# A change to a kernel

A Trainium2 kernel in raw Bass. Each change is traced through the code before it is run; then its result is given, and at the end why.

## The inputs

From the reference program:

~~~python
kernel_name = 'mk_cond_resid_d4_seqx_r4_4f458f'
~~~

The reference program's inputs, by name, type and shape:

~~~text
x: float32 [2, 1024, 256]
condB_zX: float32 [2]
condB_zY: float32 [2]
condB_zR: float32 [2]
itok_B_0_2: int32 [2]
itok_B_0_15: int32 [2]
fside_Bx8_0: float32 [2, 8]
condB_sharedgateprob: float32 [2]
L1_cond_W1: float32 [256, 64]
L1_cond_b1: float32 [64]
L1_cond_v: float32 [64]
L2_cond_fc1_w: float32 [1024, 256]
L2_cond_fc1_b: float32 [1024]
L2_cond_fc2_w: float32 [192, 1024]
L2_cond_fc2_b: float32 [192]
L2_cond_experts_w: float32 [16, 64, 1024]
L2_cond_experts_b: float32 [16, 64]
L3_cond_Wg: float32 [8, 256, 1024]
L3_cond_Wu: float32 [8, 256, 1024]
L3_cond_Wd: float32 [8, 1024, 256]
L3_cond_Sg: float32 [256, 1024]
L3_cond_Su: float32 [256, 1024]
L3_cond_Sd: float32 [1024, 256]
~~~

## The kernel

This version passes the check below. Parts that the changes do not touch are left out, as marked.

~~~python
import math
# ... lines 2 to 8 stand in the diff
    i32 = mybir.dt.int32
    ALU = mybir.AluOpType
# ... lines 11 to 18 stand in the diff
    NT = T // TB
    NTB = S // TB
    A = w1.shape[1]
    F = fc1_b.shape[0] * fc1_b.shape[1]
    FC = F // P
    KC = S // P
# ... lines 25 to 31 stand in the diff
    GROUP = 32
# ... lines 33 to 39 stand in the diff
            return ctx.enter_context(nc.sbuf_tensor(name, shape, dt))
        def sem(name):
            return ctx.enter_context(nc.semaphore(name))
        xT = sb("xT", [P, DC, T])
        sc_in = sb("sc_in", [P, scalars.shape[0]])
        ids = sb("ids", [1, B], i32)
        c0 = sb("c0", [P, B])
        neg_zr = sb("neg_zr", [P, B])
        one_less_sg = sb("one_less_sg", [P, B])
        gate = sb("gate", [P, E, NT])
        fc1_bias = sb("fc1_bias", [P, FC])
# ... lines 51 to 60 stand in the diff
        start = -(-nc.sbuf_base // 64) * 64
        sb("arena", [P, (END + 64) // 4])
        def place(name, offset, shape, dt=f32):
            return nc.alloc_sbuf_tensor_at(name, shape, dt, offset=start + offset)
        RAWS, RT, WT, XT = 4, 10, 9, 7
        raw = place("raw", RAW, [P, FCW])
# ... lines 67 to 72 stand in the diff
        h_hi = place("h_hi", FCH + 4 * KB, [P, RING, TB], f32r)
        h_lo = place("h_lo", FCH + 12 * KB, [P, RING, TB], f32r)
        top = [EARLY]
        def early(name, shape, dt=f32):
            offset = top[0]
            top[0] += -(-4 * math.prod(shape[1:]) // 32) * 32
            assert top[0] <= FCH
            return place(name, offset, shape, dt)
        x_nb = early("x_nb", [P, DC, S])
        x_up = early("x_up", [P, B, DC, S])
        x_dn = early("x_dn", [P, B, DC, S])
# ... lines 84 to 90 stand in the diff
        own_chunk = early("own_chunk", [P, KC])
        spots = early("spots", [P, PARTS, TILES, KC])
        low_part = early("low_part", [P, PARTS - 1])
        type_i = early("type_i", [P, B], i32)
        type_f = early("type_f", [P, B])
        sel = early("sel", [P, 3, B])
        w1_sb = early("w1_sb", [P, DC, A])
        b1_sb = early("b1_sb", [2 * A, 1])
# ... lines 99 to 118 left out
        ctx_parts = place("ctx_parts", FREE, [P, B, D], f32r)
        x_tok = x_up[:, :, :, :].rearrange("p b c (h s) -> p b (c h) s", s=D)
        HALF = TB // 2
        attn = x_dn[:, 0, 0, 0:TB].rearrange("p (h s) -> p h s", h=NTB)
        LAYER_BANK = [0, 4]
        SCORE_BANKS = [[2, 3], [4, 5]]
        COL_BANKS = [0, 1]
        CTX_BANK = [3, 7]
        attn_1 = x_dn[:, 1, 0, 0:TB]
        sides = [slice(0, A), slice(A, 2 * A)]
# ... lines 129 to 152 left out
        ps = ctx.enter_context(nc.psum_tensor("ps", [P, 8, TB], f32))
        FC_OUT = 2
        ACC = 0
        BANK_A, BANK_E, BANK_B = 4, 5, 6
        NEAR_BANK = 2
        TOK_BANK = [[6, 6], [6, 6]]
        SUM_BANK = [2, 6]
        WIDE = TB // KC
# ... lines 161 to 166 stand in the diff
        types_done = sem("types_done")
        near_ps = sem("near_ps")
        scal_in = sem("scal_in")
        types_in = sem("types_in")
        ids_in = sem("ids_in")
        w1_in = sem("w1_in")
        bias_in = sem("bias_in")
        x_in = [[sem(f"x_in{b}_{h}") for h in range(NTB)] for b in range(B)]
# ... lines 175 to 179 left out
        fc_in = sem("fc_in")
# ... lines 181 to 183 left out
        pool_step = sem("pool_step")
        poly_done = sem("poly_done")
# ... lines 186 to 218 left out
        fc_split = sem("fc_split")
# ... lines 220 to 222 left out
        down_done = sem("down_done")
# ... lines 224 to 259 left out
        ZX, ZY, ZR, SG, GP = 0, B, 2 * B, 3 * B, 4 * B
        CUTS = [(0, TB + 8), (TB + 8, S)]
# ... lines 262 to 265 left out
        GROUPS = ROUNDS * FC
        def earlier(e, i, by):
# ... lines 268 to 304 stand in the diff
            def piece_load(e, k):
                src = moe_w[e, k, :, :] if isinstance(e, int) else \
                    moe_w[ds(e, 1), k, :, :].rearrange("e p w -> (e p) w")
                sp.dma_start(piece[:, k % RAWS, 0:S1, :], src.rearrange("p (t m) -> p t m", m=P)) \
                  .then_inc(piece_in[k % RAWS], 16)
            sp.wait_ge(fc_split, FCW // LOW)
            for k in range(FC):
                if k >= RAWS:
                    sp.wait_ge(wlo_done, k - RAWS + 1)
                piece_load(0, k)
            with sp.Fori(1, E) as e:
                for k in range(FC):
                    sp.wait_ge(wlo_done, e * FC + k - RAWS + 1)
# ... lines 318 to 320 left out
            for n, (r, h, c) in enumerate(order):
                t = 2 * r + h
                if n == len(order) - 1:
                    sp.wait_ge(last_added, 1)
                else:
                    sp.wait_ge(acc_read, (E - 1) * ROUNDS * 4 + n + 1)
                sp.dma_start(out.rearrange("(c p) t -> p c t", p=P)[:, c, t * TB:(t + 1) * TB],
                             xT[:, c, t * TB:(t + 1) * TB]).then_inc(stored, 16)
            sp.wait_ge(stored, 16 * NT * DC)
        @block.gpsimd
        def _(pool):
            nc.gpsimd.memset(ident[:, :], 0.0).then_inc(pool_step, 1)
            nc.gpsimd.memset(beside[:, :, :], 0.0).then_inc(pool_step, 1)
            pool.wait_ge(pool_step, 2)
            def fill_where(tile, compare, fill, pattern, row, base=0):
                return nc.gpsimd.affine_select(out=tile, in_=tile, compare_op=compare, fill=fill, base=base,
# ... lines 337 to 351 stand in the diff
            fill_where(masks[0], ALU.is_ge, NEG, [[-1, P]], 1)
            fill_where(masks[1], ALU.is_ge, NEG, [[1, P]], -1)
            fill_where(masks[2], ALU.not_equal, NEG, [[-1, P]], 1)
            fill_where(flags[0], ALU.is_gt, NEG, [[1, KC], [-1, KC]], 0)
            fill_where(flags[1], ALU.is_gt, NEG, [[-1, KC], [1, KC]], 0)
            fill_where(flags[2], ALU.not_equal, NEG, [[1, KC], [-1, KC]], 0)
            for part in range(PARTS):
                fill_where(spots[:, part], ALU.not_equal, (1.0, -1.0, -1.0)[part], [[-GROUP, TILES], [-1, KC]], 1,
                           -KC * part).then_inc(spots_done, 1)
            nc.gpsimd.iota(counts[0], [[P, KC]], base=1, channel_multiplier=1, allow_small_or_imprecise_dtypes=True)
            nc.gpsimd.iota(counts[1], [[-P, KC]], base=S, channel_multiplier=-1, allow_small_or_imprecise_dtypes=True)
            nc.gpsimd.memset(counts[2], float(S - 1)).then_inc(consts_done, 1)
            pool_steps = [6]
            def link(ins):
                pool_steps[0] += 1
                ins.then_inc(pool_step, 1)
                pool.wait_ge(pool_step, pool_steps[0])
            pool.wait_ge(types_in, 16)
            link(nc.gpsimd.tensor_copy(type_f[:, :], type_i[:, :]))
            for i in range(2):
                link(nc.gpsimd.tensor_scalar(sel[:, i, :], type_f[:, :], float(i), None, ALU.is_equal))
            link(nc.gpsimd.tensor_tensor(sel[:, 2, :], sel[:, 0, :], sel[:, 1, :], ALU.add))
            nc.gpsimd.tensor_scalar(sel[:, 2, :], sel[:, 2, :], -1.0, 1.0, ALU.mult, ALU.add).then_inc(types_done, 1)
            pool.wait_ge(w1_in, 80)
# ... lines 376 to 385 stand in the diff
            nc.gpsimd.tensor_tensor(xs, xs, p5_copy[:, :], ALU.add).then_inc(last_added, 1)
        @block.scalar
        def _(act):
            act.dma_start(sc_in[:, :], scalars.partition_broadcast(P)).then_inc(scal_in, 16)
# ... lines 390 to 399 stand in the diff
                                     bias=b1_sb[:, 0:1]).then_inc(attn_done, 1)
            def score_layers():
                act.wait_ge(attn_ps, 2 * NTB)
                nc.scalar.activation(attn_1, ps[:, 4, :], ACT.Tanh, bias=b1_sb[:, 0:1]).then_inc(attn_done, 1)
            def tokens_out(b, r):
                act.wait_ge(tok_ps, 2 * b + r + 1)
                if b > 0:
                    act.wait_ge(x1_done, NTB * (b + 1))
                nc.scalar.activation(x_tok[:, b, r * KC // 2:(r + 1) * KC // 2, :].rearrange("p k d -> p (k d)"),
                                     ps[:, TOK_BANK[b][r]:TOK_BANK[b][r] + 2, :].rearrange("p n t -> p (n t)"),
                                     ACT.Copy).then_inc(tok_done, 1)
# ... lines 411 to 417 left out
            def inner_exps(h):
                act.wait_ge(probs_asked, h + 1)
                part = probs[:, 1, h * KC // NTB:(h + 1) * KC // NTB]
                nc.scalar.activation(part, part, ACT.Exp).then_inc(probs_done, 1)
# ... lines 422 to 429 left out
            def context_out(b):
                act.wait_ge(ctx_ps, b + 1)
                nc.scalar.activation(ctx_parts[:, b, :], ps[:, CTX_BANK[b], 0:D], ACT.Copy).then_inc(ctx_hi_done, 1)
            def transposed_out(b, h):
                act.wait_ge(probst_ps, NTB * b + h + 1)
                nc.scalar.activation(probs_t[:, b, h * KC // NTB:(h + 1) * KC // NTB, :].rearrange("p k l -> p (k l)"),
                                     ps[:, 4 * b + h, :], ACT.Copy).then_inc(probst_done, 1)
            def fc_weights(first, last):
                for i in range(first, last):
                    nc.scalar.activation(fcw_hi[:, i * FCP:(i + 1) * FCP], raw[:, i * FCP:(i + 1) * FCP],
                                         ACT.Copy).then_inc(fc_hi_split, 1)
            def x2_high(tb):
                for c in range(DC):
                    act.wait_ge(x2_summed, DC * tb + c + 1)
                    nc.scalar.activation(x2_hi[:, tb, c, :], xT[:, c, tb * TB:(tb + 1) * TB],
                                         ACT.Copy).then_inc(x2_hi_done, 1)
            def piece_high(e, k, after_round=True):
# ... lines 447 to 450 left out
                nc.scalar.activation(w_hi[k][:, :, :], piece[:, k % RAWS, A11:RT, :], ACT.Copy).then_inc(whi_done, 1)
            def tokens_high(p, i):
                if i < T4:
                    h, c = ((0, 0), (0, 1), (1, 1))[i]
                    tb = 2 * p + h
                    act.wait_ge(fc_summed, DC * tb + c + 1)
                    src = xT[:, c, tb * TB:(tb + 1) * TB]
                else:
                    act.wait_ge(xsum_done, 4 * p + 4)
                    src = x_sum[:, i - T4, :]
                nc.scalar.activation(xc_hi[p][i][:, :], src, ACT.Copy).then_inc(xhi_done, 1)
# ... lines 462 to 473 stand in the diff
            score_layer(0)
            tokens_out(0, 0)
            score_layer(1)
            chunk_exponentials(0)
            chunk_exponentials(1)
# ... lines 479 to 485 stand in the diff
            transposed_out(0, 1)
            fc_weights(3, 4)
            nc.scalar.activation(table_probe[:, :], b1_sb[0:A, :], ACT.Gelu)
            x2_high(0)
# ... lines 490 to 499 stand in the diff
                       (2, 3): [lambda: piece_high(0, 1, False)],
                       (2, 5): [lambda: piece_high(0, 2, False)],
                       (2, 6): [lambda: piece_high(0, 3, False)],
                       (3, 1): [lambda: piece_high(0, 4, False), lambda: tokens_high(0, B21),
                                lambda: tokens_high(0, B22)],
                       (3, 0): [lambda: tokens_high(0, B11)],
# ... lines 506 to 512 stand in the diff
                    act.wait_ge(fc_up, n + 1)
                    act.wait_ge(fc_h_ready, n + 1)
                    nc.scalar.activation(stage[:, n % PAIR, :], ps[:, n % PAIR, :], ACT.Gelu,
                                         bias=fc1_bias[:, k:k + 1]).then_inc(gelu_done, 1)
                    act.wait_ge(down_done, n + 1)
                    act.wait_ge(gelu_done, PAIR + n + 1)
                    nc.scalar.activation(h_hi[:, k % RING, :], stage[:, n % PAIR, :], ACT.Copy).then_inc(fc_hi_done, 1)
# ... lines 520 to 523 left out
            def seed(e, i):
# ... lines 525 to 528 left out
                nc.scalar.activation(ps[:, BANK_B + i % 2, :], ps[:, BANK_A, :], ACT.Copy).then_inc(seeded, 1)
            def p5_out(e, i):
# ... lines 531 to 534 left out
                nc.scalar.activation(p5_copy[:, :], ps[:, BANK_E, :], ACT.Copy).then_inc(p5_copied, 1)
# ... lines 536 to 589 left out
            nc.scalar.activation(p5_copy[:, :], ps[:, ACC + 2 * DC - 1, :], ACT.Copy,
                                 scale=gate[:, E - 1, NT - 1:NT]).then_inc(last_scaled, 1)
        @block.vector
        def _(dve):
            steps = [0]
            def link(ins):
                steps[0] += 1
                ins.then_inc(dve_step, 1)
                dve.wait_ge(dve_step, steps[0])
            def wide(ap, axis, shape):
                return ap.unsqueeze(axis).to_broadcast(shape)
# ... lines 601 to 606 stand in the diff
            nc.vector.memset(outer_w[:, :, :], 0.0).then_inc(cleared, 1)
            nc.vector.memset(exp_wide[:, :, :, :, :], 0.0).then_inc(cleared, 1)
            dve.wait_ge(scal_in, 16)
            link(nc.vector.tensor_tensor(c0[:, :], sc_in[:, ZX:ZX + B], sc_in[:, ZY:ZY + B], ALU.add))
            link(nc.vector.tensor_scalar(c0[:, :], c0[:, :], -2.0, 1.0, ALU.mult, ALU.add))
            link(nc.vector.tensor_tensor(c0[:, :], c0[:, :], sc_in[:, ZR:ZR + B], ALU.add))
            nc.vector.tensor_scalar(neg_zr[:, :], sc_in[:, ZR:ZR + B], -1.0, None, ALU.mult).then_inc(coef_done, 1)
# ... lines 614 to 623 left out
            def stencil_square(b, h):
                s0, s1 = cut(b, h)
                part = poly[:, b, :, s0:s1]
                dve.wait_ge(poly_done, NTB * b + h + 1)
                link(nc.vector.tensor_tensor(part, part, xT[:, :, b * S + s0:b * S + s1], ALU.mult))
            def stencil_tokens(b, h):
                s0, s1 = h * TB, (h + 1) * TB
                xb = xT[:, :, b * S:(b + 1) * S]
                dve.wait_ge(x_in[b][h], 16)
# ... lines 633 to 639 left out
                s0, s1 = max(s0, 1), min(s1, S - 1)
                link(nc.vector.tensor_tensor(x_nb[:, :, s0:s1], xb[:, :, s0 - 1:s1 - 1], xb[:, :, s0 + 1:s1 + 1],
                                             ALU.add))
            def stencil_rows(b, h):
                s0, s1 = CUTS[h]
                part = poly[:, b, :, s0:s1]
                dve.wait_ge(rows_summed, 16)
                link(nc.vector.scalar_tensor_tensor(part, x_up[:, b, :, s0:s1], sc_in[:, ZX + b:ZX + b + 1], part,
# ... lines 648 to 656 stand in the diff
                    dve.wait_ge(consts_done, 1)
                link(nc.vector.tensor_scalar(blend[:, b, :], blend_src[:, 0, :], sel[:, 0, b:b + 1], None, ALU.mult))
                for i in (1, 2):
                    link(nc.vector.scalar_tensor_tensor(blend[:, b, :], blend_src[:, i, :], sel[:, i, b:b + 1],
                                                        blend[:, b, :], ALU.mult, ALU.add))
            def fc_low(first, last):
                for i in LOWS[first:last]:
                    dve.wait_ge(fc_hi_split, i // 2 + 1)
# ... lines 665 to 670 stand in the diff
                    edge, inner = ((0, 1), (S - 1, S - 2))[h]
                    link(nc.vector.tensor_scalar(x_nb[:, :, edge:edge + 1],
                                                 xT[:, :, b * S + inner:b * S + inner + 1], 2.0, None, ALU.mult))
                s0, s1 = h * TB, (h + 1) * TB
                nc.vector.scalar_tensor_tensor(xT[:, :, b * S + s0:b * S + s1], x_nb[:, :, s0:s1],
                                               sc_in[:, ZY + b:ZY + b + 1], poly[:, b, :, s0:s1],
                                               ALU.mult, ALU.add).then_inc(x1_done, 1)
# ... lines 678 to 691 left out
            def masked_scores(b, h):
                dve.wait_ge(scores_ps, NTB * b + h + 1)
# ... lines 694 to 696 left out
            def chunk_maxima(b, h):
                dve.wait_ge(scores_ps, NTB * b + h + 1)
# ... lines 699 to 724 left out
            def diagonal(h):
                part = x_nb[:, h, 0:TB].rearrange("p (k l) -> p k l", l=P)
# ... lines 727 to 772 left out
            def own_scaling(b, h):
                scale = own_recip[:, half(h)] if b == 0 else recip[:, b, half(h)]
                nc.vector.tensor_tensor(probs[:, b, half(h)], probs[:, b, half(h)],
                                        wide(scale, 2, [P, KC // NTB, P]), ALU.mult) \
                  .then_inc(probs_scaled, 1)
            def outer_scaling(b):
                shape = [P, TILES, PARTS, KC]
# ... lines 780 to 789 left out
            def ctx_low(b):
                dve.wait_ge(ctx_hi_done, b + 1)
                dve.wait_ge(masked_parts, 2)
                nc.vector.scalar_tensor_tensor(ctx_parts[:, b, :], ps[:, CTX_BANK[b], 0:D], low_part[:, 1:2],
                                               ctx_parts[:, b, :].bitcast(f32), ALU.mult,
                                               ALU.subtract).then_inc(ctx_done, 1)
# ... lines 796 to 801 left out
            def outer_spread(b, h):
                shape = [P, KC // NTB, P]
# ... lines 804 to 813 left out
            def x2_low(tb):
                for c in range(DC):
                    dve.wait_ge(x2_hi_done, DC * tb + c + 1)
                    nc.vector.tensor_tensor(x2_lo[:, tb, c, :], xT[:, c, tb * TB:(tb + 1) * TB],
                                            x2_hi[:, tb, c, :].bitcast(f32), ALU.subtract).then_inc(x2_done, 1)
            def piece_sums(e, k):
# ... lines 820 to 822 left out
                nc.vector.tensor_tensor(w[S1], w[A21], w[A22], ALU.add).then_inc(wsum_done, 1)
                nc.vector.tensor_tensor(w[S3], w[A11], w[A21], ALU.subtract).then_inc(wsum_done, 1)
                dve.wait_ge(wsum_done, done + 1)
                nc.vector.tensor_tensor(w[S2], w[S1], w[A11], ALU.subtract).then_inc(wsum_done, 1)
                dve.wait_ge(wsum_done, done + 3)
                nc.vector.tensor_tensor(w[S4], w[A12], w[S2], ALU.subtract).then_inc(wsum_done, 1)
            def piece_low(e, k):
                dve.wait_ge(whi_done, e * FC + k + 1)
                nc.vector.tensor_tensor(w_lo[k][:, :, :], piece[:, k % RAWS, A11:RT, :],
                                        w_hi[k][:, :, :].bitcast(f32), ALU.subtract).then_inc(wlo_done, 1)
            def token_block(p, h, c):
                return xT[:, c, (2 * p + h) * TB:(2 * p + h + 1) * TB]
            def token_sums(p, first):
                t4, t1, t2, t3 = (x_sum[:, i, :] for i in range(4))
                b11, b21, b12, b22 = (token_block(p, h, c) for h in range(2) for c in range(2))
                if first:
                    dve.wait_ge(fc_summed, DC * (2 * p + 2))
                    nc.vector.tensor_tensor(t1, b12, b11, ALU.subtract).then_inc(xsum_done, 1)
                    nc.vector.tensor_tensor(t3, b22, b12, ALU.subtract).then_inc(xsum_done, 1)
                else:
                    dve.wait_ge(xsum_done, 4 * p + 1)
                    nc.vector.tensor_tensor(t2, b22, t1, ALU.subtract).then_inc(xsum_done, 1)
                    dve.wait_ge(xsum_done, 4 * p + 3)
                    nc.vector.tensor_tensor(t4, b21, t2, ALU.subtract).then_inc(xsum_done, 1)
            def tokens_low(p, i):
                dve.wait_ge(xhi_done, XT * p + i + 1)
                src = token_block(p, *((0, 0), (0, 1), (1, 1))[i]) if i < T4 else x_sum[:, i - T4, :]
                nc.vector.tensor_tensor(xc_lo[p][i][:, :], src, xc_hi[p][i][:, :].bitcast(f32),
# ... lines 851 to 860 stand in the diff
            masked_scores(0, 0)
            inner_maxima(0, 0)
# ... lines 863 to 884 left out
            between = {(0, 0): [lambda: fc_low(5, 6), lambda: stencil_square(1, 0)],
# ... lines 886 to 894 left out
                       (1, 1): [lambda: outer_exponents(1), lambda: inner_exponents(1, 0),
                                lambda: inner_exponents(1, 1)],
# ... lines 897 to 906 stand in the diff
                     (2, 1): [lambda: piece_sums(0, 1)],
                     (2, 2): [lambda: piece_low(0, 0)],
# ... lines 909 to 920 left out
            def gate1_seed(e, i):
# ... lines 922 to 924 left out
                nc.vector.tensor_tensor(ps[:, BANK_E, :], ps[:, BANK_B + i % 2, :], p5_copy[:, :],
                                        ALU.add).then_inc(g1_seeded, 1)
            for tb in range(NT):
                b = tb // NTB
                for k in range(FC):
                    n = FC * tb + k
                    dve.wait_ge(fc_hi_done, n + 1)
                    nc.vector.tensor_tensor(h_lo[:, k % RING, :], stage[:, n % PAIR, :],
                                            h_hi[:, k % RING, :].bitcast(f32), ALU.subtract).then_inc(fc_h_ready, 1)
# ... lines 934 to 939 left out
                dve.wait_ge(down_done, RING + FC * (tb + 1))
# ... lines 941 to 1021 left out
        def _(pe):
            def mm(out_ap, lhsT, rhs, first, last, shared=False):
                return nc.tensor.matmul(out_ap, lhsT, rhs, start=first, stop=last, skip_group_check=shared)
            def score_layer(h):
                pe.wait_ge(x1_done, h + 1)
                for c in range(DC):
                    chunks = xT[:, c, h * TB:(h + 1) * TB].rearrange("p (j i l) -> p i j l", i=2, l=P)
                    for i, side in enumerate(sides):
                        last = mm(ps[side, LAYER_BANK[h], 0:HALF].rearrange("p (j l) -> p j l", l=P), w1_sb[:, c, :],
                                  chunks[:, i], c == 0, c == DC - 1, True)
                last.then_inc(attn_ps, 1)
            def score_layers():
                pe.wait_ge(x1_done, 2 * NTB)
                for c in range(DC):
                    for h in range(NTB):
                        last = mm(ps[sides[h], 4, :], w1_sb[:, c, :], xT[:, c, S + h * TB:S + (h + 1) * TB],
# ... lines 1038 to 1040 left out
            def to_tokens(b, r):
                if r == 1 and TOK_BANK[b][1] == TOK_BANK[b][0]:
                    pe.wait_ge(tok_done, 2 * b + 1)
                for k in range(KC // 2):
                    for c in range(DC):
                        at = k * D + c * P
                        s0 = b * S + (r * KC // 2 + k) * P
                        last = nc.tensor.transpose(ps[:, TOK_BANK[b][r] + at // TB, at % TB:at % TB + P],
                                                   xT[:, c, s0:s0 + P], ident[:, :])
                last.then_inc(tok_ps, 1)
            def scores(b, h):
                if b == 0:
                    pe.wait_ge(attn_done, h + 1)
                    for i, side in enumerate(sides):
                        last = mm(ps[:, SCORE_BANKS[h][i], 0:HALF], v_wide[side, :], attn[side, h, :], True, True)
# ... lines 1056 to 1059 left out
            def score_columns(b, h):
                for j in range(HALF // P):
                    for i, side in enumerate(sides):
                        m = h * HALF // P + j
                        last = mm(ps[:, COL_BANKS[i], m * WIDE:(m + 1) * WIDE], attn[side, h, j * P:(j + 1) * P],
                                  v_wide[side, 0:WIDE], True, True)
                last.then_inc(cols_ps, 1)
            def outer_sums(b):
# ... lines 1068 to 1070 left out
                mm(ps[:, SUM_BANK[b], SUMS], ones[:, :], exp_wide[:, b, :, 0, :], True, True).then_inc(outer_ps, 1)
                for c in range(KC):
# ... lines 1073 to 1075 left out
                    last = mm(ps[tile, CTX_BANK[b], 0:D], exp_wide[:, b, c].rearrange("p g k -> p (g k)"),
                              x_tok[:, b, c, :], c < TILES, c >= TILES, True)
                last.then_inc(ctx_ps, 1)
# ... lines 1079 to 1081 left out
            def weights_transposed(b, h):
                pe.wait_ge(probs_scaled, NTB * b + h + 1)
                for i in range(KC // NTB):
                    last = nc.tensor.transpose(ps[:, 4 * b + h, i * P:(i + 1) * P],
                                               probs[:, b, h * KC // NTB + i, :], ident[:, :])
                last.then_inc(probst_ps, 1)
            def pooled(b, h):
                pe.wait_ge(probst_done, NTB * b + h + 1)
# ... lines 1090 to 1098 left out
                pe.wait_ge(outert_done, NTB * b + h + 1)
# ... lines 1100 to 1105 left out
                outer(1)
            def keep_warm(n, bank=2):
# ... lines 1108 to 1122 stand in the diff
            score_layer(0)
            pe.wait_ge(v_done, 1)
            to_tokens(0, 0)
# ... lines 1126 to 1134 left out
            pe.wait_ge(chunks_asked, NTB)
# ... lines 1136 to 1150 left out
            def up(bank, k, tb, split_before=None):
                for c in range(DC):
                    if split_before is not None:
                        pe.wait_ge(x2_done, split_before + c + 1)
                    at = c * F + k * P
                    last = split_mm(ps[:, bank, :], ((fcw_hi[:, at:at + P], fcw_lo[:, at:at + P]),
                                                     (x2_hi[:, tb, c, :], x2_lo[:, tb, c, :])), c == 0, c == DC - 1)
                return last
            def fc_down(weights, bank, k):
                for c in range(DC):
                    wh, wl = weights(c, k)
                    last = split_mm(ps[:, bank + c, :], ((wh, wl), (h_hi[:, k % RING, :], h_lo[:, k % RING, :])),
                                    k == 0, k == FC - 1)
                return last
# ... lines 1165 to 1172 left out
            def down(e, i, h, c):
# ... lines 1174 to 1179 left out
                last = split_mm(ps[:, ACC + DC * h + c, :], ((w_hi[k][:, D0 - 1 + c, :], w_lo[k][:, D0 - 1 + c, :]),
# ... lines 1181 to 1183 left out
            def down_high_first(e, i, h):
# ... lines 1185 to 1187 left out
                for c in range(DC):
                    bank = ps[:, ACC + DC * h + c, :]
# ... lines 1190 to 1192 left out
                for c in range(DC):
                    last = mm(ps[:, ACC + DC * h + c, :], w_hi[k][:, D0 - 1 + c, :], low, False, True, True)
                last.then_inc((down0_done, down1_done)[h], 1)
            def down_by_chunk(e, i):
                k, n = i % FC, e * GROUPS + i
                pe.wait_ge(h0_hi_done, n + 1)
                for c in range(DC):
                    bank = ps[:, ACC + c, :]
# ... lines 1201 to 1245 left out
            pe.wait_ge(fc_split, 2)
            for tb in range(NT):
                b = tb // NTB
                for kind, k in ORDER:
                    n = FC * tb + k
                    if kind == "up":
                        if n == 1:
                            pe.wait_ge(x2_summed, NT)
                        if n == FC // 2:
                            pe.wait_ge(fc_split, 4)
                        pe.wait_ge(gelu_done, n + 1)
                        up(n % PAIR, k, tb, DC * tb if k == 0 else None).then_inc(fc_up, 1)
                        for stage_of_1 in between.get((tb, k), []):
# ... lines 1259 to 1272 stand in the diff
                            scores(1, 1)
                            to_tokens(1, 1)
                        if (tb, k) == (NT - 1, FC - 3):
# ... lines 1276 to 1278 left out
                        if (tb, k) == (NT - 1, FC - 2):
# ... lines 1280 to 1295 left out
def kernel(x, condB_zX, condB_zY, condB_zR, itok_B_0_2, itok_B_0_15, fside_Bx8_0, condB_sharedgateprob,
# ... lines 1297 to 1299 left out
    import numpy as np
    import concourse.bacc as bacc
    from concourse.bass_utils import run_bass_kernel_spmd
    P = 128
    def rows_of(w):
        w = np.asarray(w)
# ... lines 1306 to 1321 stand in the diff
        "expert_ids": np.asarray(itok_B_0_15),
# ... lines 1323 to 1333 stand in the diff
    nc = bacc.Bacc("TRN2", target_bir_lowering=False, num_devices=1)
    args, given = [], {}
    for name, a in arrays.items():
        given[f"in_{name}"] = np.ascontiguousarray(a)
        args.append(nc.dram_tensor(f"in_{name}", a.shape, mybir.dt.from_np(a.dtype), kind="ExternalInput").ap())
    B, S, _ = x.shape
# ... lines 1340 to 1343 stand in the diff
~~~

## The check

Each version is built for the chip and then run in the instruction-level simulator with its race detector on. The run must end, and the outputs must be finite and agree with the reference within bounds. A version can fail by a data race, a semaphore race, a deadlock, NaN or inf, wrong values, a read of memory that it has not written, or a refusal by the build. The simulator fills memory that was never written with NaN and refuses most reads of bytes that still belong to an earlier tile. The race detector takes semaphore waits and drains, with what follows from them, as order. Queue order serves between TensorE's matmuls and transposes, except in the row-tile case below; on another engine it does not order a compute instruction's write after an earlier compute instruction's read, whatever the distance. It also counts as data races, when nothing orders them, two engines on one PSUM bank and 32-partition quadrant, reads included; two matmuls from different row tiles of one tiling mode into one bank and quadrant; and two Pool instructions in which different Q7 cores both read or both write the same 16 partitions, the cores being counted from each operand's start partition. A wait on an engine's compute instruction covers its earlier compute instructions. Most reads of SBUF or PSUM bytes last written under another tensor's name are refused, padding included.

## Change 1, to the kernel above

~~~diff
--- before.py
+++ after.py
@@ -2,7 +2,7 @@
 import concourse.bass as bass
 from concourse import mybir
 from contextlib import ExitStack
-def stencil_attention_experts(nc, x_rows, scalars, types, expert_ids, w1, b1, v, fc1_w, fc1_b, fc2_w, fc2_b,
+def stencil_attention_experts(nc, x_rows, x_sides, scalars, types, expert_ids, w1, b1, v, fc1_w, fc1_b, fc2_w, fc2_b,
                               experts_w, experts_b, moe_w, out):
     f32 = mybir.dt.float32
     f32r = mybir.dt.float32r
@@ -11,8 +11,7 @@
     ACT = mybir.ActivationFunctionType
     AX = mybir.AxisListType.X
     P = 128
-    B, S = x_rows.shape[1:]
-    D = x_rows.shape[0] - 2
+    D, B, S = x_rows.shape
     DC = D // P
     T = B * S
     TB = 512
@@ -25,7 +24,7 @@
     E = moe_w.shape[0]
     EG = E - 1
     UP = DC * F
-    SHARED = fc2_w.shape[2]
+    SHARED = fc2_w.shape[3]
     NEG = -1e30
     PAIR = 2
     RING = 4
@@ -33,7 +32,7 @@
     TILES = P // GROUP
     PARTS = 3
     ds = bass.ds
-    WARM = 8
+    WARM = 9
     FILL = [10, 2]
     with ExitStack() as ctx:
         def sb(name, shape, dt=f32):
@@ -51,10 +50,8 @@
         out_bias = sb("out_bias", [P, B, DC])
         NB = P + KC * KC + KC
         LOW = TB
-        LOWS = [0, 2, 1, 3, 4, 6, 5, 7, 8, 9]
-        FC2 = [UP] * B
-        FC2B = [UP + FC * P * (1 + b) for b in range(B)]
-        FCW = UP + FC * P * (1 + B)
+        LOWS = [0, 2, 1, 3, 4, 6, 5, 7]
+        FCW = UP + DC * FC * P
         FCP = FC * P
         KB = 1024
         FREE, RAW, FCWS, X2S, EARLY, FCH, END = (KB * k for k in (0, 6, 26, 66, 98, 168, 188))
@@ -67,6 +64,7 @@
         piece = place("piece", RAW, [P, RAWS, RT, P])
         fcw_hi = place("fcw_hi", FCWS, [P, FCW], f32r)
         fcw_lo = place("fcw_lo", FCWS + 20 * KB, [P, FCW], f32r)
+        raw_1 = place("raw_1", FCWS + 16 * KB, [P, DC * FC, P - SHARED])
         x2_hi = place("x2_hi", X2S, [P, NT, DC, TB], f32r)
         x2_lo = place("x2_lo", X2S + 16 * KB, [P, NT, DC, TB], f32r)
         stage = place("stage", FCH, [P, PAIR, TB])
@@ -84,7 +82,8 @@
         poly = early("poly", [P, B, DC, S])
         outer_t = place("outer_t", top[0] - 16 * KB, [P, B, DC, S], f32r)[:, :, 1, :]
         ident = early("ident", [P, P])
-        beside = early("beside", [P, 2 * DC, P])
+        beside = early("beside", [P, DC, P])
+        beside_zx = early("beside_zx", [P, DC, P])
         ones = early("ones", [P, P])
         blend_src = early("blend_src", [P, 3, NB])
         blend = early("blend", [P, B, NB])
@@ -161,6 +160,12 @@
         SUMS = slice(KC, KC + KC * KC)
         EX, F_OUT, F_IN = (slice(0, KC * KC), slice(KC * KC, KC * KC + KC), slice(KC * KC + KC, KC * KC + 2 * KC))
         beside_done = sem("beside_done")
+        beside_scaled = sem("beside_scaled")
+        near_seeded = sem("near_seeded")
+        banks_set = sem("banks_set")
+        fc_in_1 = sem("fc_in_1")
+        part_hi_done = sem("part_hi_done")
+        part_done = sem("part_done")
         cleared = sem("cleared")
         spots_done = sem("spots_done")
         consts_done = sem("consts_done")
@@ -268,37 +273,41 @@
             return (e, i - by) if i >= by else (e - 1, i - by + GROUPS)
         def starts(e, i, n):
             return isinstance(e, int) and e * GROUPS + i < n
-        def fc2_cols(tile, b, c):
-            at = FC2[b] if c == 0 else FC2B[b]
-            return tile[:, at:at + FC * P].rearrange("p (k m) -> p k m", m=P)
+        def fc2_cols(tile):
+            return tile[:, UP:FCW].rearrange("p (n m) -> p n m", m=P)
+        def expert_cols(tile, h):
+            return tile[:, UP:FCW].rearrange("p (c k m) -> p c k m", c=DC, m=P) \
+                [:, :, h * FC // 2:(h + 1) * FC // 2, SHARED:P]
+        def raw_cols(h):
+            return raw_1[:, :, :].rearrange("p (c k) m -> p c k m", c=DC)[:, :, h * FC // 2:(h + 1) * FC // 2, :]
         @block.sync
         def _(sp):
             def x_load(b, h):
                 s0, s1 = ((0, CUTS[0][1] + 8), (CUTS[0][1] + 8, S))[h]
                 sp.dma_start(xT[:, :, b * S + s0:b * S + s1],
-                             x_rows[1:1 + D, b, s0:s1].rearrange("(c p) s -> p c s", p=P)).then_inc(x_in[b][h], 16)
+                             x_rows[:, b, s0:s1].rearrange("(c p) s -> p c s", p=P)).then_inc(x_in[b][h], 16)
             def neighbours_load():
-                sp.dma_start(x_up[:, 1, :, :], x_rows[2:2 + D, 1, :].rearrange("(c p) s -> p c s", p=P)) \
+                sp.dma_start(x_up[:, 1, :, :], x_sides[0, :, :].rearrange("(c p) s -> p c s", p=P)) \
                   .then_inc(rows_in, 16)
                 sp.wait_ge(x1_done, NTB)
-                sp.dma_start(x_nb[:, :, 1:S - 1], x_rows[1:1 + D, 1, 0:S - 2].rearrange("(c p) s -> p c s", p=P)) \
+                sp.dma_start(x_nb[:, :, 1:S - 1], x_rows[:, 1, 0:S - 2].rearrange("(c p) s -> p c s", p=P)) \
                   .then_inc(tokens_in, 16)
             x_load(0, 0)
             x_load(0, 1)
-            sp.dma_start(w1_sb[:, :, :], w1.rearrange("(c p) a -> p c a", p=P)).then_inc(w1_in, 16)
+            sp.dma_start(w1_sb[:, :, :], w1.rearrange("(p c) a -> p c a", p=P)).then_inc(w1_in, 16)
             for side in sides:
                 sp.dma_start(b1_sb[side, :], b1.unsqueeze(1)).then_inc(w1_in, 16)
                 sp.dma_start(v_sb[side, :], v.unsqueeze(1)).then_inc(w1_in, 16)
             sp.dma_start(raw[:, 0:UP].rearrange("p (c f) -> p c f", c=DC), fc1_w).then_inc(fc1_in, 16)
-            sp.dma_start(fc2_cols(raw, 0, 0), fc2_w[:, :, 0:P]).then_inc(fc_in, 16)
+            sp.dma_start(fc2_cols(raw)[:, :, 0:SHARED], fc2_w.rearrange("p c k m -> p (c k) m")).then_inc(fc_in, 16)
             sp.wait_ge(ids_in, 16)
             for b in range(B):
-                sp.dma_start(fc2_cols(raw, b, 1)[:, :, 0:SHARED - P], fc2_w[:, :, P:SHARED]).then_inc(fc_in, 16)
                 eid = sp.value_load(ids[0:1, b:b + 1], min_val=0, max_val=experts_w.shape[0] - 1)
-                sp.dma_start(fc2_cols(raw, b, 1)[:, :, SHARED - P:P],
-                             experts_w[ds(eid, 1), :, :, :].rearrange("e p k m -> (e p) k m")).then_inc(fc_in, 16)
-                sp.dma_start(out_bias[SHARED - P:P, b, 1:2],
-                             experts_b[ds(eid, 1), :].rearrange("e m -> m e")).then_inc(bias_in, 16)
+                sp.dma_start((fc2_cols(raw)[:, :, SHARED:P], raw_1[:, :, :])[b],
+                             experts_w[ds(eid, 1), :, :, :, :].rearrange("e p c k m -> (e p) (c k) m")) \
+                  .then_inc((fc_in, fc_in_1)[b], 16)
+                sp.dma_start(out_bias[SHARED:P, b, :],
+                             experts_b[ds(eid, 1), :].rearrange("e (m c) -> (e m) c", c=DC)).then_inc(bias_in, 16)
             x_load(1, 0)
             x_load(1, 1)
             neighbours_load()
@@ -337,15 +346,13 @@
                                                pattern=pattern, channel_multiplier=row)
             fill_where(ident[:, :], ALU.not_equal, 1.0, [[-1, P]], 1).then_inc(beside_done, 1)
             for c in range(DC):
-                fill_where(beside[:, 2 * c, :], ALU.not_equal, 1.0, [[-1, P]], 1, 1).then_inc(pool_step, 1)
+                fill_where(beside[:, c, :], ALU.not_equal, 1.0, [[-1, P]], 1).then_inc(pool_step, 1)
                 pool.wait_ge(pool_step, 3 + 2 * c)
-                fill_where(beside[:, 2 * c, :], ALU.not_equal, 1.0, [[-1, P]], 1, -1).then_inc(pool_step, 1)
+                fill_where(beside[:, c, :], ALU.not_equal, 1.0, [[-1, P]], 1, (1, -1)[c]).then_inc(pool_step, 1)
                 pool.wait_ge(pool_step, 4 + 2 * c)
-                fill_where(beside[:, 2 * c, :], ALU.not_equal, 2.0, [[P, P]], 1, (-1, -(P - 2) - P * (P - 1))[c]) \
+                fill_where(beside[:, c, :], ALU.not_equal, 2.0, [[P, P]], 1, (0, -(P - 1) * (P + 1))[c]) \
                   .then_inc(beside_done, 1)
-                fill_where(beside[:, 2 * c + 1, :], ALU.not_equal, 1.0, [[P, P]], 1, (-P * (P - 1), -(P - 1))[c]) \
-                  .then_inc(beside_done, 1)
-            pool.wait_ge(cleared, 5)
+            pool.wait_ge(cleared, 4)
             masks = [blend_src[:, i, 0:P] for i in range(3)]
             flags = [blend_src[:, i, P:P + KC * KC].rearrange("p (k c) -> p k c", c=KC) for i in range(3)]
             counts = [blend_src[:, i, P + KC * KC:NB] for i in range(3)]
@@ -376,10 +383,10 @@
             nc.gpsimd.tensor_tensor(v_wide[:, :], ones[:, :], v_sb[:, 0:1].to_broadcast([2 * A, P]),
                                     ALU.mult).then_inc(v_done, 1)
             pool.wait_ge(rows_in, 16)
-            pool.dma_start(x_up[:, 1, :, :], x_rows[0:D, 1, :].rearrange("(c p) s -> p c s", p=P),
+            pool.dma_start(x_up[:, 1, :, :], x_sides[1, :, :].rearrange("(c p) s -> p c s", p=P),
                            accum_op=ALU.add).then_inc(rows_summed, 16)
             pool.wait_ge(tokens_in, 16)
-            pool.dma_start(x_nb[:, :, 1:S - 1], x_rows[1:1 + D, 1, 2:S].rearrange("(c p) s -> p c s", p=P),
+            pool.dma_start(x_nb[:, :, 1:S - 1], x_rows[:, 1, 2:S].rearrange("(c p) s -> p c s", p=P),
                            accum_op=ALU.add).then_inc(tokens_summed, 16)
             pool.wait_ge(last_scaled, 1)
             xs = xT[:, DC - 1, (NT - 1) * TB:NT * TB]
@@ -390,10 +397,18 @@
             act.dma_start(type_i[:, :], types.partition_broadcast(P)).then_inc(types_in, 16)
             act.dma_start(ids[:, :], expert_ids.unsqueeze(0)).then_inc(ids_in, 16)
             def stencil_poly(b, h):
-                s0, s1 = (h * TB, (h + 1) * TB) if b == 0 else CUTS[h]
+                s0, s1 = CUTS[h]
                 act.wait_ge(x_in[b][h], 16)
                 nc.scalar.activation(poly[:, b, :, s0:s1], xT[:, :, b * S + s0:b * S + s1], ACT.Identity,
                                      bias=c0[:, b:b + 1], scale=neg_zr[:, b:b + 1]).then_inc(poly_done, 1)
+            def near_seed(h):
+                act.wait_ge(x_in[0][h], 16)
+                act.wait_ge(banks_set, 1)
+                nc.scalar.activation(ps[:, NEAR_BANK + DC * h:NEAR_BANK + DC * (h + 1), :],
+                                     xT[:, :, h * TB:(h + 1) * TB], ACT.Copy, scale=c0[:, 0:1]).then_inc(near_seeded, 1)
+            def squares(h):
+                nc.scalar.activation(poly[:, 0, :, h * TB:(h + 1) * TB], xT[:, :, h * TB:(h + 1) * TB],
+                                     ACT.Square).then_inc(poly_done, 1)
             def score_layer(h):
                 act.wait_ge(attn_ps, h + 1)
                 nc.scalar.activation(attn[:, h, :], ps[:, LAYER_BANK[h], 0:HALF], ACT.Tanh,
@@ -462,12 +477,16 @@
             act.wait_ge(beside_done, 1)
             nc.scalar.activation(table_probe[:, :], ident[0:A, 0:1], ACT.Tanh)
             act.wait_ge(coef_done, 1)
-            stencil_poly(0, 0)
-            stencil_poly(0, 1)
+            act.wait_ge(beside_done, 1 + DC)
+            nc.scalar.activation(beside_zx[:, :, :], beside[:, :, :], ACT.Copy, scale=sc_in[:, ZX:ZX + 1]) \
+              .then_inc(beside_scaled, 1)
+            near_seed(0)
+            squares(0)
+            near_seed(1)
+            squares(1)
             act.dma_start(fc1_bias[:, :], fc1_b).then_inc(bias_in, 16)
             for b in range(B):
-                act.dma_start(out_bias[:, b, 0:1], fc2_b[0:P].unsqueeze(1)).then_inc(bias_in, 16)
-                act.dma_start(out_bias[0:SHARED - P, b, 1:2], fc2_b[P:SHARED].unsqueeze(1)).then_inc(bias_in, 16)
+                act.dma_start(out_bias[0:SHARED, b, :], fc2_b.rearrange("(p c) -> p c", c=DC)).then_inc(bias_in, 16)
             act.wait_ge(fc1_in, 16)
             fc_weights(0, 2)
             act.wait_ge(w1_in, 80)
@@ -479,7 +498,7 @@
             outer_exps(0)
             factor_exps()
             tokens_out(0, 1)
-            act.wait_ge(fc_in, 16 * (1 + 2 * B))
+            act.wait_ge(fc_in, 32)
             fc_weights(2, 3)
             context_out(0)
             transposed_out(0, 0)
@@ -490,10 +509,11 @@
             between = {(0, 0): [lambda: stencil_poly(1, 0)],
                        (0, 1): [lambda: stencil_poly(1, 1)],
                        (0, 2): [lambda: x2_high(1)],
-                       (0, 3): [lambda: fc_weights(4, FCW // FCP)],
                        (0, 7): [lambda: score_layers(), lambda: tokens_out(1, 0), lambda: tokens_out(1, 1)],
                        (1, 2): [lambda: outer_exps(1), lambda: inner_exps(0), lambda: inner_exps(1)],
                        (1, 4): [lambda: context_out(1)],
+                       (1, 6): [lambda: expert_high(0)],
+                       (2, 0): [lambda: expert_high(1)],
                        (1, 7): [lambda: transposed_out(1, 0), lambda: transposed_out(1, 1),
                                 lambda: x2_high(2)],
                        (2, 1): [lambda: piece_high(0, 0, False), lambda: x2_high(3)],
@@ -506,7 +526,11 @@
                        (3, 2): [lambda: tokens_high(0, T4)],
                        (3, 3): [lambda: tokens_high(0, T1), lambda: tokens_high(0, T2)],
                        (3, 4): [lambda: tokens_high(0, T3)]}
-            act.wait_ge(bias_in, 16 * (1 + 3 * B))
+            def expert_high(h):
+                act.wait_ge(fc_in_1, 16)
+                act.wait_ge(down_done, RING + FC + (h + 1) * FC // 2)
+                nc.scalar.activation(expert_cols(fcw_hi, h), raw_cols(h), ACT.Copy).then_inc(part_hi_done, 1)
+            act.wait_ge(bias_in, 16 * (1 + 2 * B))
             for tb in range(NT):
                 for k in range(FC):
                     n = FC * tb + k
@@ -601,6 +625,7 @@
             nc.vector.sem_inc(gelu_done, PAIR)
             nc.vector.sem_inc(fc_h_ready, PAIR)
             nc.vector.sem_inc(down_done, RING)
+            nc.vector.memset(ctx_parts[:, :, :].bitcast(f32), 0.0).then_inc(cleared, 1)
             nc.vector.memset(blend_src[:, :, :], 0.0).then_inc(cleared, 1)
             nc.vector.memset(spots[:, :, :, :], 0.0).then_inc(cleared, 1)
             nc.vector.memset(ones[:, :], 1.0).then_inc(cleared, 1)
@@ -648,9 +673,11 @@
                                                     ALU.mult, ALU.add))
             def stencil_near(h):
                 dve.wait_ge(near_ps, h + 1)
+                dve.wait_ge(poly_done, h + 1)
                 part = poly[:, 0, :, h * TB:(h + 1) * TB]
-                link(nc.vector.scalar_tensor_tensor(part, ps[:, NEAR_BANK + DC * h:NEAR_BANK + DC * (h + 1), :],
-                                                    sc_in[:, ZX:ZX + 1], part, ALU.mult, ALU.add))
+                link(nc.vector.scalar_tensor_tensor(part, part, neg_zr[:, 0:1],
+                                                    ps[:, NEAR_BANK + DC * h:NEAR_BANK + DC * (h + 1), :],
+                                                    ALU.mult, ALU.add))
             def masks(b):
                 if b == 0:
                     dve.wait_ge(types_done, 1)
@@ -665,6 +692,10 @@
                     nc.vector.tensor_tensor(fcw_lo[:, i * LOW:(i + 1) * LOW], raw[:, i * LOW:(i + 1) * LOW],
                                             fcw_hi[:, i * LOW:(i + 1) * LOW].bitcast(f32),
                                             ALU.subtract).then_inc(fc_split, 1)
+            def expert_low(h):
+                dve.wait_ge(part_hi_done, h + 1)
+                nc.vector.tensor_tensor(expert_cols(fcw_lo, h), raw_cols(h), expert_cols(fcw_hi, h).bitcast(f32),
+                                        ALU.subtract).then_inc(part_done, 1)
             def stencil_last(b, h):
                 if b > 0:
                     dve.wait_ge(tokens_summed, 16)
@@ -851,10 +882,8 @@
                                         ALU.subtract).then_inc(xlo_done, 1)
             stencil_tokens(0, 0)
             stencil_tokens(0, 1)
-            stencil_square(0, 0)
             stencil_near(0)
             stencil_last(0, 0)
-            stencil_square(0, 1)
             stencil_near(1)
             stencil_last(0, 1)
             masks(0)
@@ -897,10 +926,11 @@
                        (1, 2): [lambda: gates(), lambda: inner_sums(1, 0), lambda: inner_sums(1, 1)],
                        (1, 4): [lambda: outer_denominators(1), lambda: denominators(1), lambda: outer_scaling(1),
                                 lambda: own_scaling(1, 0)],
-                       (1, 5): [lambda: own_scaling(1, 1), lambda: fc_low(8, 10)],
-                       (1, 6): [lambda: ctx_low(1)],
+                       (1, 5): [lambda: own_scaling(1, 1)],
+                       (1, 6): [lambda: ctx_low(1), lambda: expert_low(0)],
                        (1, 7): [lambda: outer_rows_split(1), lambda: outer_spread(1, 0), lambda: outer_spread(1, 1),
                                 lambda: pooled_added(2), lambda: x2_low(2)],
+                       (2, 0): [lambda: expert_low(1)],
                        (2, 1): [lambda: pooled_added(3)],
                        (2, 2): [lambda: x2_low(3)]}
             ahead = {(2, 0): [lambda: piece_sums(0, 0)],
@@ -1108,15 +1138,19 @@
                 for _ in range(n):
                     mm(ps[:, bank, 0:P], ident[:, :], ident[:, :], True, True)
             def neighbours(h):
-                pe.wait_ge(x_in[0][h], 16)
+                pe.wait_ge(near_seeded, h + 1)
                 for c in range(DC):
-                    bank = ps[:, NEAR_BANK + DC * h + c, :]
-                    for i, d in enumerate((c, 1 - c)):
-                        last = mm(bank, beside[:, 2 * c + i, :], xT[:, d, h * TB:(h + 1) * TB], i == 0, i == DC - 1)
+                    last = mm(ps[:, NEAR_BANK + DC * h + c, :], beside_zx[:, c, :], xT[:, 1 - c, h * TB:(h + 1) * TB],
+                              False, True, True)
                 last.then_inc(near_ps, 1)
+            pe.wait_ge(cleared, 1)
+            for i in range(DC * NTB):
+                last = mm(ps[:, NEAR_BANK + i, :], ctx_parts[:, 0, 0:P], ctx_parts[:, :, :].rearrange("s b d -> s (b d)"),
+                          True, True)
+            last.then_inc(banks_set, 1)
             pe.wait_ge(beside_done, 1)
             keep_warm(WARM)
-            pe.wait_ge(beside_done, 1 + 2 * DC)
+            pe.wait_ge(beside_scaled, 1)
             neighbours(0)
             neighbours(1)
             pe.wait_ge(w1_in, 80)
@@ -1259,14 +1293,17 @@
                             stage_of_1()
                     else:
                         if k == 0:
-                            pe.wait_ge(fc_split, 6 + 4 * b)
-                            if tb > 0:
+                            if tb == 0:
+                                pe.wait_ge(fc_split, 6)
+                            else:
                                 pe.wait_ge(fc_summed, DC * tb)
                         if n == FC // 2:
                             pe.wait_ge(fc_split, 8)
+                        if tb == NTB and k % (FC // 2) == 0:
+                            pe.wait_ge(part_done, 2 * k // FC + 1)
                         pe.wait_ge(fc_h_ready, PAIR + n + 1)
-                        last = fc_down(lambda c, k: (fc2_cols(fcw_hi, b, c)[:, k, :], fc2_cols(fcw_lo, b, c)[:, k, :]),
-                                    FC_OUT, k)
+                        last = fc_down(lambda c, k: (fc2_cols(fcw_hi)[:, c * FC + k, :],
+                                                     fc2_cols(fcw_lo)[:, c * FC + k, :]), FC_OUT, k)
                         last.then_inc(down_done, 1)
                         if (tb, k) == (0, FC - 3):
                             scores(1, 0)
@@ -1306,16 +1343,25 @@
         return np.moveaxis(w.reshape(*w.shape[:-2], w.shape[-2] // P, P, w.shape[-1]), -3, -2)
     x = np.asarray(x)
     D = x.shape[2]
+    DC = D // P
+    def feature_rows(w):
+        w = np.asarray(w)
+        return w.reshape(*w.shape[:-2], P, DC, w.shape[-1])
+    def feature_columns(w):
+        return np.moveaxis(w.reshape(*w.shape[:-1], w.shape[-1] // DC, DC), -1, -3)
+    features = [DC * p + c for c in range(DC) for p in range(P)]
     reflected = [1, *range(D), D - 2]
+    sides = [[reflected[d + 2] for d in features], [reflected[d] for d in features]]
     gate_w, up_w, down_w = (np.concatenate([np.asarray(routed), np.asarray(shared)[None]]) for routed, shared in
                             ((L3_cond_Wg, L3_cond_Sg), (L3_cond_Wu, L3_cond_Su), (L3_cond_Wd, L3_cond_Sd)))
-    chunks = [rows_of(w).reshape(w.shape[0], P, w.shape[1] // P, -1, P).transpose(0, 3, 1, 2, 4)
+    chunks = [feature_rows(w).reshape(w.shape[0], P, w.shape[1] // P, -1, P).transpose(0, 3, 1, 2, 4)
               for w in (gate_w, up_w)]
-    down_chunks = down_w.reshape(down_w.shape[0], -1, P, down_w.shape[2] // P, P)
+    down_chunks = down_w.reshape(down_w.shape[0], -1, P, P, DC)
     moe = [chunks[1][:, :, :, 0], chunks[0][:, :, :, 0], chunks[0][:, :, :, 1], chunks[1][:, :, :, 1],
-           down_chunks[:, :, :, 0], down_chunks[:, :, :, 1]]
+           down_chunks[:, :, :, :, 0], down_chunks[:, :, :, :, 1]]
     arrays = {
-        "x_rows": x.transpose(2, 0, 1)[reflected],
+        "x_rows": x.transpose(2, 0, 1)[features],
+        "x_sides": x[1].T[np.array(sides)],
         "scalars": np.concatenate([np.asarray(a).ravel() for a in
                                    (condB_zX, condB_zY, condB_zR, condB_sharedgateprob, fside_Bx8_0)]),
         "types": np.asarray(itok_B_0_2),
@@ -1323,11 +1369,11 @@
         "w1": np.asarray(L1_cond_W1),
         "b1": np.asarray(L1_cond_b1),
         "v": np.asarray(L1_cond_v),
-        "fc1_w": rows_of(np.asarray(L2_cond_fc1_w).T),
+        "fc1_w": feature_rows(np.asarray(L2_cond_fc1_w).T),
         "fc1_b": np.asarray(L2_cond_fc1_b).reshape(-1, P).T,
-        "fc2_w": rows_of(np.asarray(L2_cond_fc2_w).T),
+        "fc2_w": feature_columns(rows_of(np.asarray(L2_cond_fc2_w).T)),
         "fc2_b": np.asarray(L2_cond_fc2_b),
-        "experts_w": rows_of(np.asarray(L2_cond_experts_w).transpose(0, 2, 1)),
+        "experts_w": feature_columns(rows_of(np.asarray(L2_cond_experts_w).transpose(0, 2, 1))),
         "experts_b": np.asarray(L2_cond_experts_b),
         "moe_w": np.concatenate(moe, axis=-1),
     }
@@ -1340,4 +1386,4 @@
     args.append(nc.dram_tensor("out_x", (D, B * S), mybir.dt.float32, kind="ExternalOutput").ap())
     stencil_attention_experts(nc, *args)
     r = run_bass_kernel_spmd(nc, [given], core_ids=[0])
-    return np.ascontiguousarray(r.results[0]["out_x"].reshape(D, B, S).transpose(1, 2, 0))
+    return np.ascontiguousarray(r.results[0]["out_x"].reshape(DC, P, B, S).transpose(2, 3, 1, 0).reshape(B, S, D))
~~~

### Trace

1. The hunks, in the diff's order.
   - Signature gains `x_sides`; `D, B, S = x_rows.shape`; `SHARED = fc2_w.shape[3]`; `WARM` goes 8 to 9.
   - `LOWS` shrinks to 8 entries; `FCW = UP + DC*FC*P`; `raw_1` is placed at FCWS+16 KB; `beside` becomes [P, DC, P] and `beside_zx` is new.
   - Six new semaphores; `fc2_cols`, `expert_cols`, `raw_cols`; sync loads changed, expert 1 going to `raw_1` on `fc_in_1`.
   - Pool: three fills per c on `beside`; wait `cleared` 4; one accumulate load, into `x_up`, from `x_sides`.
   - Act: `near_seed`, `squares`, `beside_zx`, two `out_bias` loads, `fc_in` 32, `expert_high`, `bias_in` 16*(1+2B).
   - DVE: memset of `ctx_parts`, `stencil_near` rewritten, `expert_low`, squares removed for b=0.
   - PE: zero matmuls set banks 2..5, `neighbours` accumulates on seeds, down waits changed.
   - Host: feature permutation p, c with d = DC*p + c.

2. Sizes. The names give d4, TB=512, NTB=2, S=1024, B=2, NT=4, and DC=2 (banks `NEAR_BANK + DC*h`). `(tb, k)` reaches 7 and `h_hi` has RING 4, so FC=8 and F=1024. UP=2048, FCP=1024, FCW=2048+2*8*128=4096. Raw spans 6 KB to 22 KB of a 20 KB window. `fcw_hi` is 16 KB at 26 KB, ending at 42 KB; `raw_1` starts there at FCWS+16 KB; `fcw_lo` starts at FCWS+20 KB=46 KB. The room for `raw_1` is 4 KB: 16*(P-SHARED)*4 bytes, so P-SHARED must be at most 64. Before, the shared width ran past P (`SHARED - P`) and the expert wrote P-(SHARED-P) columns of the second chunk. Shared plus expert widths make 256. With the new form SHARED is half the old shared width, so 192 gives 96 and an expert width of 64 gives 32 per chunk: 16*32*4=2 KB. It fits; `fcw_lo` ends at 62 KB below 66 KB.

3. Is P-SHARED wide enough to match the experts? Host `feature_columns(w)` reshapes the last axis to (m, DC), moves DC to -3: from [P, FC, N] through [P, FC, N/2, 2] to [P, 2, FC, N/2]. `fc2_w.shape[3]` is then N/2. Output column n = DC*m + c, m below SHARED for the shared part; the expert part continues at n = 2*SHARED + 2*m + c. That agrees with `out_bias[SHARED:P, b, :]` from `(m c)` and with feature d = DC*p + c.

4. The permutation elsewhere. `w1.rearrange("(p c) a -> p c a")` gives row 2p+c. Fc1 `feature_rows` gives [P, DC, F]. MoE gate/up chunks: `feature_rows` [E,P,DC,F] reshaped (E,P,8... `w.shape[1]//P` =2, -1, P) transposed to [E, k, P, 2, P], as before. Down: [E, k, P, m, c], indexed last. Output `reshape(DC, P, B, S).transpose(2,3,1,0)` gives d=p*DC+c. `out` writes "(c p)" rows, so row c*P+p. Consistent. Attention is token wise with `x_tok` holding features in c-major order and context pooled back the same way. Gate scalars carry no feature axis.

5. Neighbours. For feature 2p (c=0): neighbours 2p+1 (c=1, p) and 2p-1 (c=1, p-1). Only the other chunk contributes: one matmul with rhs chunk 1-c. `beside[:, 0, m]`: fill 1 where row-col=0, then row-col+1=0, i.e. row=m-1. Right. At m=0 reflection requires neighbour 1 twice: third fill where row+128*m=0 gives 2.0 at row 0, m=0. For c=1, feature 2m+1: neighbours 2m and 2m+2: row=m, and row-col-1=0, row=m+1. Last: m=127: row+128m = 127+128*127=127*129; base -(127)*(129). Row 127, column 127 gets 2. Right: feature 255 reflects to 254 (c=0, p=127).

6. Fill counts on `pool_step`: two memsets, value 2. First c: waits 3 then 4; second: 5 then 6. `pool_steps=[6]` agrees. The third fill follows the wait on the second, and `beside_done` totals 1+DC=3. For the third fill of c=1 the wait on 6 covers earlier instructions. The act waits `beside_done` 1+DC, which covers every fill.

7. The seed: act writes c0*x, PE adds zX*neighbours, DVE adds neg_zr*x². Poly before was x*(c0 - zr*x) plus zX*near. Equal. `squares(h)` writes x² into `poly[:, 0]`; DVE waits `poly_done` h+1. Later `poly_done` for b=1: `NTB*b+h+1`=3, and `stencil_poly(1, ...)` runs third. Matches. `c0` and `neg_zr`: act waits `coef_done`; the neg_zr instruction carries it after linked c0. DVE reads its own `neg_zr` through a pointer; is it waited on? Its `then_inc(coef_done)` has no DVE wait, but `poly_done` came from act after `coef_done`, so the wait follows transitively.

8. Has_written bits. Zero matmuls `start=True` on `ps[:, 2+i, :]` for i=0..3, lhsT `ctx_parts[:, 0, 0:P]` (f32r), rhs `ctx_parts` flattened: B*D=512 columns. All bits of four banks become set. Act then overwrites data after `banks_set`; matmuls with start False accumulate, which the Trainium skill's PSUM page says happens where the bit is set. Between them: `keep_warm(WARM)` writes `bank=2` columns 0:P with start=True! Nine matmuls on PE after `banks_set`, into NEAR_BANK=2. Default `keep_warm(n, bank=2)`, call `keep_warm(WARM)`.

9. Does that collide with the seed? `near_seed(0)` writes banks 2 and 3 on act after `x_in`, `banks_set`, and program order after `beside_scaled`, itself after `beside_done` 3. PE keep_warm needs only `beside_done` 1. Act's seed is not ordered after the keep_warm matmuls: `banks_set` increments before them. PE then waits `beside_scaled` after keep_warm. So keep_warm (first waits ident, about nine short matmuls) and the seed write of bank 2 have no semaphore edge. Does any line close it? `near_seed` waits: `x_in[0][h]`, `banks_set` 1. Beyond these act waited `beside_done` and `coef_done`, which come from Pool and DVE. None comes from PE after keep_warm.

10. Further effect: start=True clears the bank-2 bits over the whole bank and sets only columns 0:128. Then `neighbours(0)` with start False, c=0, overwrites columns 128:512 of bank 2, losing c0*x there. So values are wrong too, regardless of timing. The `bank` argument could only differ in the printed call, which is `keep_warm(WARM)` unchanged, and the diff's context shows `mm(ps[:, bank, 0:P], ident...)`.

11. Remaining places. `ctx_parts` is at FREE=0 with B*D*4=2 KB, and `cleared` 1 covers it as the first memset; `cleared` 4 covers the Pool's. `expert_high(0)` waits `down_done` 4+8+4=16... meaning 12 downs, tb=1 k=0..3, before overwriting columns k 0..3; it is placed at (1,6), where 12 is met. `part_done` at tb=2, k=0 needs 1, k=4 needs 2. `between[(2,0)]` follows tb 1's last down; `down_done` 20 is met. `bias_in`: 1+2+2=5 matches.

12. Ranking. The unordered bank-2 accesses of PE and act hold without any semaphore between them, and the detector judges order rather than time. The bit clearing gives finite wrong values, seen only at the end comparison. The detector would report during the run, so the race is met first. The forecast is a data race on PSUM bank 2, with wrong values behind it.

Verdict before the run: it fails with a data race (chance of passing: 5 in 100).

### Result

The version failed with a data race.

~~~text
PsumBankConflict: PSUM bank conflict (core 0): Activation WRITE(ps) and the earlier PE WRITE(ps) both use PSUM bank 2, partitions 0-31, and nothing orders them: the earlier instruction is PE instruction #13 and engine Activation is only synchronized with PE instructions through #4.
Prior Instruction I-3277 :  PE Matmult out=[dt.float32@ps_set+1024:[[4096, 128], [1, 128]]] in=[dt.float32@ident_64_set:[[128, 128], [1, 128]], dt.float32@ident_64_set:[[128, 128], [1, 128]]] start_tensor_calc=True stop_tensor_calc=True tile_size=(128, 128) tile_position=(0, 0) 
Current Instruction I-402 : ACT Activation wait:S[banks_set]>=1 out=[dt.float32@ps_set+1024:[[4096, 128], [1, 1024]]] in=[dt.float32@xT_set:[[4096, 128], [2048, 2], [1, 512]], 0, dt.float32@c0_set:[[2, 128], [1, 1]], 0] func=ActivationFunctionType.Copy  update:S[near_seeded]++1
~~~

## Trying a fix

Steps 8 to 10 found this. The message's PE instruction #13 is the ninth matmul of `keep_warm(WARM)`, after four zero matmuls; Activation is synchronized only through #4, which raises `banks_set`. One repair is to keep these warm-up writes out of seeded banks 2 to 5.

~~~diff
--- before.py
+++ after.py
@@ -1150,5 +1150,5 @@
             last.then_inc(banks_set, 1)
             pe.wait_ge(beside_done, 1)
-            keep_warm(WARM)
+            keep_warm(WARM, TOK_BANK[0][0])
             pe.wait_ge(beside_scaled, 1)
             neighbours(0)
~~~

Bank 6 is outside the four banks prepared for the seeds, so the warm-up neither meets the write of Activation nor clears their written-bits. Its next printed writer is `to_tokens(0, 0)`, also on PE, and Activation reads only after `tok_ps`. No semaphore count or space changes. What remains are faults the early stop hid: the reused expert columns, left-out users of the low arena, or a value error in the permutation. Chance of passing: 83 in 100.

The patched version passed the check.

The pass confirms that bank 6 closes the reported fault and that no second fault stops the simulator; the patched version was not run on a chip. It cures the fault: the nine warm-up matmuls stay, with no wait added and no part of the change given up. The run does not show by itself that the cleared bits would have spoiled values. No other call of `keep_warm` is printed; that any left-out call does no harm rests on the pass.

## Why change 1 failed

The rule is the check's own: two engines on one PSUM bank and quadrant need an order between them, and a wait on one PE instruction gives ScalarE no order with the PE instructions queued after it. Before the change, the warm-up stood in bank 2 ahead of PE's own `start=True` matmuls, and VectorE read the bank only after `near_ps`.

A chip could be harmed: where the two accesses meet in time, the Trainium skill's PSUM page says that the collision raises an error and that the ScalarE write is mostly dropped.

The trace in hindsight. The forecast was right. Steps 8 and 9 decided it, and both hold. Step 4's account of attention and step 11's placing of `expert_high` lean on left-out lines, `ORDER` among them. The patched version settles the doubts about the fit, the permutation and the counts in the simulator. Step 10's second fault, the cleared bits, was not reached in the run; the patched version does not have it, since its warm-up no longer touches bank 2.

To carry over. When a change seeds a PSUM bank from ScalarE and accumulates on it, check every PE write between the matmul that sets the bits and the accumulation, warm-up matmuls with default banks included, both for order and for bits cleared by `start=True`.
